# A change to a kernel

A Trainium2 kernel in raw Bass. Each change is traced through the code before it is run; then its result is given, and at the end why.

## The inputs

From the reference program:

~~~python
kernel_name = 'mk_conv_preact_d2_conv_nhwc384_r4_37ca4e'
~~~

The reference program's inputs, by name, type and shape:

~~~text
x: float32 [32, 56, 56, 96]
L0_conv_qkv_w: float32 [288, 96]
L0_conv_qkv_b: float32 [288]
L0_conv_proj_w: float32 [96, 96]
L0_conv_proj_b: float32 [96]
L0_conv_rel_table: float32 [169, 12]
~~~

## The kernel

This version passes the check below. Parts that the changes do not touch are left out, as marked.

~~~python
from contextlib import ExitStack
import numpy as np
import concourse.bass as bass
from concourse import mybir
F32 = mybir.dt.float32
BF16 = mybir.dt.bfloat16
ALU = mybir.AluOpType
ACT = mybir.ActivationFunctionType
AX = mybir.AxisListType
IMAGES, SIDE, C = 32, 56, 96
WIN, SHIFT, HEADS = 7, 3, 12
L = WIN * WIN
D = C // HEADS
UNITS = SIDE // WIN
PAIRS = SIDE // WIN // 2
STEPS = UNITS * PAIRS
TOK = UNITS * L
HQ = 4
HG = HEADS // HQ
HP = HEADS // 2
HALF = HEADS // 2 * L
SC = HEADS * L
VC = 2 * (D + 1)
GRP = 3
EPS = 1e-5
TINY = 1e-36
ROWS2 = 2 * SIDE
TILES = 4
GROUPS = SIDE // (2 * TILES)
GTOK = TILES * ROWS2
ALL_UNITS = IMAGES * UNITS
ALL_STEPS = IMAGES * STEPS
ALL_GROUPS = IMAGES * GROUPS
LOADS = UNITS
LOAD_AT, FILL_AT, STATS_AT, HIGH_AT, LOW_AT = -74, -46, -45, -24, -22
QK_AT, V_AT, O_AT, TURN_O_AT, PROJ_AT, X1_AT, X1_STATS_AT = -11, 0, 6, 7, 8, 9, 11
STAGE_AT = -6
Y_AT, WIDE_AT, DEEP_AT, RATIO_AT, OUT_AT, STORE_AT = 45, 46, 47, 48, 49, 50
NORM1 = dict(aggr=-17, mean=-16, dev=-15, var=-15, root=-14, scale=-13, bias=-13, fold=-12, fold_v=-2)
NORM2 = dict(aggr=38, mean=39, dev=40, var=40, root=41, scale=42, bias=42, fold=43)
FIRST_SLOT, END_SLOT = LOAD_AT, STEPS * (IMAGES - 1) + 4 * GROUPS + STORE_AT
K_ID, K_ROLL, K_BAND, K_GRP = 0, 128, 240, 336
K_MASK = 432
K_HALF = K_MASK + 4 * L
K_WIDE = K_HALF + 2
K_COUNT = K_WIDE + ROWS2
K_N = K_COUNT + ROWS2
def shape_constants():
    k = np.zeros((128, K_N), np.float32)
    k[:, K_ID:K_ID + 128] = np.eye(128)
    for j in range(2 * SIDE):
        k[j // SIDE * SIDE + (j % SIDE + SHIFT) % SIDE, K_ROLL + j] = 1
    for c in range(C):
        k[max(0, c - 10):min(C, c + 10), K_BAND + c] = 1
        k[c // GRP * GRP:(c // GRP + 1) * GRP, K_GRP + c] = 1.0 / GRP
    place = (np.arange(SIDE) + SHIFT) % SIDE
    near = (np.abs(place[:, None] - place[None, :]) <= 2).astype(np.float32)
    for h in range(2):
        rows = slice(SIDE * h, SIDE * h + SIDE)
        k[rows, K_WIDE + SIDE * h:K_WIDE + SIDE * h + SIDE] = near
        k[rows, K_COUNT + SIDE * h:K_COUNT + SIDE * h + SIDE] = near * near.sum(0)[None, :]
    t = np.arange(L)
    region = [t // WIN >= WIN - SHIFT, t % WIN >= WIN - SHIFT]
    for last_row in range(2):
        for last_col in range(2):
            for w in range(2):
                cut = np.zeros((L, L), bool)
                if last_row:
                    cut |= region[0][:, None] != region[0][None, :]
                if last_col and w == 1:
                    cut |= region[1][:, None] != region[1][None, :]
                at = K_MASK + (2 * last_row + last_col) * L
                k[64 * w:64 * w + L, at:at + L] = np.where(cut, -100.0, 0.0)
    for h in range(2):
        k[64 * h:64 * h + L, K_HALF + h] = 1
    return k
def units(s, at):
    k = s - at
    return [k // 4] if k % 4 == 0 and 0 <= k // 4 < ALL_UNITS else []
def images(s, at):
    k = s - at
    return [k // STEPS] if k % STEPS == 0 and 0 <= k // STEPS < IMAGES else []
def group_of(k):
    m, v = divmod(k - Y_AT // 4, UNITS)
    return GROUPS * m + v if 0 <= m < IMAGES and v < GROUPS else None
def groups(s, at):
    k = s - at
    if k % 4:
        return []
    g = group_of(k // 4 + Y_AT // 4)
    return [] if g is None else [g]
def steps(j):
    return [j] if 0 <= j < ALL_STEPS else []
def build(nc, x, wT, bias_row, pT, pb_row, flipped, consts, out):
    ctx = ExitStack()
    with ctx:
        def sb(name, shape, dt=F32):
            return ctx.enter_context(nc.sbuf_tensor(name, shape, dt))
        def psum(name, shape):
            return ctx.enter_context(nc.psum_tensor(name, shape, F32))
        def signal(name):
            return ctx.enter_context(nc.semaphore(name))
        K = sb("K", [128, K_N])
        ident = K[:, K_ID:K_ID + 128]
# ... lines 105 to 110 left out
        WT = sb("WT", [C + 1, 3 * C])
        W32 = sb("W32", [C + 1, 3 * C])
        WH = sb("WH", [C + 1, 3 * C], BF16)
        WL = sb("WL", [C + 1, 3 * C], BF16)
        PT = sb("PT", [C + 1, C])
        DG = sb("DG", [C + 1, C])
        table = [sb(f"table{i}", [128, SC]) for i in range(4)]
        tok_in = [sb(f"tok_in{i}", [2 * SIDE, 4, C]) for i in range(LOADS)]
        X = [sb(f"X{i}", [C, UNITS * TOK]) for i in range(2)]
        XH = sb("XH", [C + 1, UNITS * TOK + 16], BF16)
        XL = sb("XL", [C + 1, UNITS * TOK + 16], BF16)
        qn = [[sb(f"qn{p}{i}", [C, 2 * TOK], BF16) for i in range(2)] for p in "hl"]
        kn = [[sb(f"kn{p}{i}", [C, 2 * TOK], BF16) for i in range(2)] for p in "hl"]
        QS = [sb(f"QS{i}", [128, HG, 2 * TOK + 16], BF16) for i in range(2)]
        KS = sb("KS", [128, HG, 2 * TOK], BF16)
        KE = [sb(f"KE{i}", [128, HEADS, 2 * TOK], BF16) for i in range(2)]
        V = [sb(f"V{i}", [128, UNITS, HP, 2, D + 1]) for i in range(2)]
        T = [sb(f"T{i}", [128, HEADS, 64]) for i in range(4)]
        MX = [sb(f"MX{i}", [128, HEADS]) for i in range(4)]
        P32 = [sb(f"P32{i}", [128, HEADS, L]) for i in range(3)]
        bias_raw = P32[0][:, :, :].rearrange("p h k -> p (h k)").rearrange("p (k h) -> p k h", h=HEADS)
        rden = sb("rden", [128, PAIRS * HEADS])
        O = [sb(f"O{i}", [128, PAIRS, C]) for i in range(2)]
        OT = sb("OT", [C + 1, TOK])
        X1 = [sb(f"X1{i}", [C + 1, SIDE, SIDE]) for i in range(2)]
        Y = sb("Y", [ROWS2, TILES, C])
        SQ = sb("SQ", [ROWS2, TILES, C])
        wsq = sb("wsq", [C, GTOK])
        wy2 = sb("wy2", [C, GTOK])
        rd = sb("rd", [ROWS2, TILES * C])
        dent = sb("dent", [ROWS2, TILES * C])
        numt = sb("numt", [ROWS2, TILES * C])
        tok_out = [sb(f"tok_out{i}", [ROWS2, TILES, C]) for i in range(2)]
        stats = [sb(f"stats{i}", [C, UNITS, 6]) for i in range(2)]
        mv = [sb(f"mv{i}", [C, 2]) for i in range(2)]
        g = [sb(f"g{i}", [C, 14]) for i in range(2)]
# ... lines 147 to 151 left out
        bankA, bankB, bankC = (psum(f"pM{i}", [128, 512]) for i in range(3))
# ... lines 153 to 161 left out
        stored = [signal(f"stored{i}") for i in range(2)]
        xT_made = signal("xT_made")
        x_kept = signal("x_kept")
# ... lines 165 to 170 left out
        ql_made = signal("ql_made")
        kh_made = signal("kh_made")
        kl_made = signal("kl_made")
# ... lines 174 to 180 left out
        p_made = signal("p_made")
        pv_made = signal("pv_made")
        rden_made = signal("rden_made")
        o_made = signal("o_made")
        oT_made = signal("oT_made")
        o_kept = signal("o_kept")
        proj_made = signal("proj_made")
        x1_made = signal("x1_made")
        x1_stats = signal("x1_stats")
        norm_pe = [signal("norm1_pe"), signal("norm2_pe")]
        norm_dve = [signal("norm1_dve"), signal("norm2_dve")]
        norm_act = [signal("norm1_act"), signal("norm2_act")]
        PE_LINKS, ACT_LINKS, DVE_LINKS = 3, 2, (16, 12)
        y_made = signal("y_made")
        sq_kept = signal("sq_kept")
        y_kept = signal("y_kept")
        wsq_made = signal("wsq_made")
        wsq_kept = signal("wsq_kept")
        wy_made = signal("wy_made")
# ... lines 200 to 209 left out
        def win_order(ap):
            return ap.rearrange("c (w i j) -> c i w j", w=UNITS, i=WIN)
        def image_rows(first, h2, tiles):
            rows = [(first + h2 + 2 * t + SHIFT) % SIDE for t in range(tiles)]
            cut = [t for t in range(1, tiles) if rows[t] < rows[t - 1]]
            edges = [0] + cut + [tiles]
            return [(a, b - a, rows[a]) for a, b in zip(edges[:-1], edges[1:])]
        def unit_runs(u):
            return [(h2, run) for h2 in range(2) for run in image_rows(WIN * u, h2, 4 - h2)]
        def store_runs(v):
            return [(h2, run) for h2 in range(2) for run in image_rows(2 * TILES * v, h2, TILES)]
        def loads_before(U):
            return 16 * sum(len(unit_runs(u % UNITS)) for u in range(U % LOADS, U + 1, LOADS))
        def stores_before(G):
            return 16 + 32 * sum(len(store_runs(k % GROUPS)) for k in range(G % 2, G, 2))
        scores_operands = [KS, QS[0], QS[1], KE[0], KE[1]]
        block = ctx.enter_context(nc.Block())
        @block.sync
        def _(sp):
            def load(U):
                m, u = divmod(U, UNITS)
                if U >= LOADS:
                    sp.wait_ge(xT_made, U - LOADS + 1)
                for h2, (t, n, row) in unit_runs(u):
                    src = x[m][row:row + 2 * n - 1:2, :, :].rearrange("t w c -> w t c")
                    sp.dma_start(tok_in[U % LOADS][SIDE * h2:SIDE * h2 + SIDE, t:t + n, :], src
                                 ).then_inc(loaded[U % LOADS], 16)
            def stage(S):
                b = S % 2
                sp.wait_ge(kl_made, 2 * S + 2)
                if S:
                    sp.wait_ge(staged, 16 * (3 * HG + HQ) * S)
                for r, part in enumerate((0, 0, 1)):
                    for gq in range(HG):
                        sp.dma_start(KS[r:128:4, gq, :], kn[part][b][32 * gq:32 * gq + 32, :]
                                     ).then_inc(k_stacked, 16)
                sp.wait_ge(ql_made, 2 * S + 2)
                if S >= 2:
                    sp.wait_ge(scores_made, 2 * PAIRS * (S - 1))
                for r, part in enumerate((0, 1, 0)):
                    for gq in range(HG):
                        sp.dma_start(QS[b][r:128:4, gq, 0:2 * TOK], qn[part][b][32 * gq:32 * gq + 32, :]
                                     ).then_inc(staged, 16)
                sp.wait_ge(k_stacked, 16 * 3 * HG * (S + 1))
                for i in range(HQ):
                    rows = slice(32 * i, 32 * i + 32)
                    sp.dma_start(KE[b][rows, i::HQ, :], KS[rows, :, :]).then_inc(staged, 16)
            def store(G):
                m, v = divmod(G, GROUPS)
                sp.wait_ge(out_made, G + 1)
                for h2, (t, n, row) in store_runs(v):
                    dst = out[m][row:row + 2 * n - 1:2, :, :].rearrange("t w c -> w t c")
                    at, cut = SIDE * h2, SIDE - SHIFT
                    sp.dma_start(dst[SHIFT:, :, :], tok_out[G % 2][at:at + cut, t:t + n, :]
                                 ).then_inc(stored[G % 2], 16)
                    sp.dma_start(dst[0:SHIFT, :, :], tok_out[G % 2][at + cut:at + SIDE, t:t + n, :]
                                 ).then_inc(stored[G % 2], 16)
            sp.dma_start(K[:, :], consts).then_inc(consts_in, 16)
            for U in range(UNITS):
                load(U)
            sp.dma_start(WT[0:C, :], wT).then_inc(consts_in, 16)
            sp.dma_start(WT[C:C + 1, :], bias_row).then_inc(consts_in, 16)
            sp.dma_start(PT[0:C, :], pT).then_inc(consts_in, 16)
            sp.dma_start(PT[C:C + 1, :], pb_row).then_inc(consts_in, 16)
            for i in range(2):
                sp.dma_start(tok_out[i][0:1, 0, :], pb_row).then_inc(stored[i], 16)
            sp.wait_ge(pool_fills, 1)
            for q in range(L):
                i, j = q // WIN, q % WIN
                src = flipped[WIN - 1 - i:2 * WIN - 1 - i, WIN - 1 - j:2 * WIN - 1 - j, :]
                sp.dma_start(bias_raw[q:q + 65:64, :, :].rearrange("p (i j) h -> p i (j h)", i=WIN),
                             src.rearrange("(o i) j h -> o i (j h)", o=1).broadcast_to([2, WIN, WIN * HEADS])
                             ).then_inc(bias_in, 16)
            sp.wait_ge(dve_fills, len(scores_operands))
            for s in range(FIRST_SLOT, END_SLOT + 1):
                for U in units(s, LOAD_AT):
                    if U >= UNITS:
                        load(U)
                for U in units(s, STAGE_AT - 4):
                    if U % 2:
                        stage(U // 2)
                for G in groups(s, STORE_AT):
                    store(G)
            for i in range(2):
                sp.wait_ge(stored[i], stores_before(ALL_GROUPS + (ALL_GROUPS - i) % 2))
        @block.tensor
        def _(pe):
            def turn_x(U):
                pe.wait_ge(loaded[U % LOADS], loads_before(U))
                k = (4 * U + FILL_AT - 2) // 4
                G = group_of(k)
                if G is not None:
                    pe.wait_ge(y_kept, G + 1)
                elif k >= 0:
                    pe.wait_ge(v_kept, 2 * (k + 1))
                elif U:
                    pe.wait_ge(x_kept, U)
                for t in range(4):
                    n = 2 * SIDE if t < 3 else SIDE
                    mm = pe.transpose(bankA[0:C, 2 * SIDE * t:2 * SIDE * t + n], tok_in[U % LOADS][0:n, t, :],
                                      roll[0:n, 0:n])
                mm.then_inc(xT_made, 1)
            def project(dst, col, u, done):
                xs = slice(TOK * u, TOK * u + TOK)
                pe.matmul(dst[0:C, 0:TOK], WH[:, col:col + C], XH[:, xs], start=True, stop=False)
                pe.matmul(dst[0:C, 0:TOK], WH[:, col:col + C], XL[:, xs], start=False, stop=False)
                pe.matmul(dst[0:C, 0:TOK], WL[:, col:col + C], XH[:, xs], start=False, stop=True
                          ).then_inc(done, 1)
            def qk(U):
                m, u = divmod(U, UNITS)
                if u == 0:
                    pe.wait_ge(norm_dve[0], DVE_LINKS[0] * m + 14)
                pe.wait_ge(xl_made, U + 1)
                if U >= 5:
                    pe.wait_ge(x1_made, U - 4)
                elif U:
                    pe.wait_ge(ql_made, U)
                project(bankB, 0, u, q_made)
                G = group_of(U - 4)
                if G is not None:
                    pe.wait_ge(out_made, G + 1)
                elif U:
                    pe.wait_ge(kl_made, U)
                project(bankC, C, u, k_made)
            def values(U):
                m, u = divmod(U, UNITS)
                if u == 0:
                    pe.wait_ge(norm_dve[0], DVE_LINKS[0] * m + 16)
                pe.wait_ge(xl_made, min(U + 2, ALL_UNITS) if u < UNITS - 1 else U + 1)
                if U >= 2:
                    pe.wait_ge(o_kept, U - 1)
                else:
                    pe.wait_ge(x_kept, U + 12)
                for w in range(2):
                    for p in range(PAIRS):
                        at = TOK * u + L * (2 * p + w)
                        xh, xl = XH[:, at:at + 64], XL[:, at:at + 64]
                        col = (2 * p + w) * C // 2
                        for part, (lhs, rhs) in enumerate(((xh, WH), (xh, WL), (xl, WH))):
                            for h in range(2):
                                wv = rhs[:, 2 * C:3 * C].rearrange("c (a h d) -> c a h d", h=2, d=D)
                                mm = pe.matmul(bankA[64 * h:64 * h + 64, col:col + C // 2], lhs, wv[:, :, h, :],
                                               start=(part == 0), stop=(part == 2))
                mm.then_inc(v_made, 1)
            def scores(j):
                U, p = divmod(j, PAIRS)
                u = U % UNITS
                if j % (2 * PAIRS) == 0:
# ... lines 358 to 360 left out
                Q, E = QS[u // 2 % 2], KE[u // 2 % 2]
                for w in range(2):
                    at = TOK * (u % 2) + L * (2 * p + w)
                    for gq, h0, h1 in ((0, 0, 4), (1, 4, 6), (1, 6, 8), (2, 8, 12)):
                        bank, col = divmod(h0 * L, HALF)
                        mm = pe.matmul(pS[64 * w:64 * w + 64, bank, col:col + (h1 - h0) * L],
                                       Q[:, gq, at:at + 64], E[:, h0:h1, at:at + L], start=True, stop=True)
                mm.then_inc(scores_made, 1)
            def turn_scores(j):
                pe.wait_ge(shifted, j + 1)
                if j:
                    pe.wait_ge(p_made, j)
                for h in range(HP):
                    c, at = divmod(h, HP // 2)
                    mm = pe.transpose(pP[:, c, 128 * at:128 * at + 128], T[j % 4][:, 2 * h:2 * h + 2, :], ident)
                mm.then_inc(turned, 1)
            def times_v(j):
                U, p = divmod(j, PAIRS)
                pe.wait_ge(p_made, j + 1)
                if p == 0:
                    pe.wait_ge(v_kept, 2 * U + 2)
                    if U:
                        pe.wait_ge(o_made, U)
                for h in range(HP):
                    col = VC * (HP * p + h)
                    for w in range(2):
                        mm = pe.matmul(pO[64 * w:64 * w + L, col:col + VC], P32[j % 3][:, 2 * h + w, :],
                                       V[U % 2][:, 2 * p + w, h, :, :], start=True, stop=True)
                mm.then_inc(pv_made, 1)
            def turn_o(U):
                pe.wait_ge(o_made, U + 1)
                if U + 13 < ALL_UNITS:
                    pe.wait_ge(x_kept, U + 14)
                elif group_of(U + 1) is not None:
                    pe.wait_ge(y_kept, group_of(U + 1) + 1)
                elif U + 1 < ALL_UNITS:
                    pe.wait_ge(v_kept, 2 * (U + 2))
                for p in range(PAIRS):
                    mm = pe.transpose(bankA[0:C, 128 * p:128 * p + 128], O[U % 2][:, p, :], ident)
                mm.then_inc(oT_made, 1)
            def project_o(U):
                pe.wait_ge(o_kept, U + 1)
                G = group_of(U + 1)
                if G is not None:
                    pe.wait_ge(dent_made, G + 1)
                elif U + 4 < ALL_UNITS:
                    pe.wait_ge(ql_made, U + 5)
                pe.matmul(bankB[0:C, 0:TOK], PT[:, :], OT[:, :], start=True, stop=True).then_inc(proj_made, 1)
            def norm_mean(m, which):
                pe.wait_ge(norm_dve[which], DVE_LINKS[which] * m + 1)
                wait_for_statistics_bank(m, which, "mean")
                pe.matmul(bankA[0:C, 0:1], group, mv[which][:, 0:1], start=True, stop=True
                          ).then_inc(norm_pe[which], 1)
            def norm_variance(m, which):
                pe.wait_ge(norm_dve[which], DVE_LINKS[which] * m + 4)
                wait_for_statistics_bank(m, which, "var")
                pe.matmul(bankA[0:C, 0:1], group, g[which][:, V2:V2 + 1], start=True, stop=True
                          ).then_inc(norm_pe[which], 1)
            def norm_bias(m, which):
                pe.wait_ge(norm_dve[which], DVE_LINKS[which] * m + 10)
                wait_for_statistics_bank(m, which, "bias")
                if which:
                    pe.matmul(bankA[C:C + 1, 0:C], g[1][:, NB:NB + 1], ident[0:C, 0:C], start=True, stop=True
                              ).then_inc(norm_pe[1], 1)
                else:
                    pe.matmul(bankA[C:C + 1, 0:3 * C], g[0][:, NB:NB + 1], WT[0:C, :], start=True, stop=True
                              ).then_inc(norm_pe[0], 1)
            def wait_for_statistics_bank(m, which, link):
                s = STEPS * m + (NORM1, NORM2)[which][link]
                for U in units(s, V_AT):
                    pe.wait_ge(v_kept, 2 * U + 2)
                for G in groups(s, Y_AT):
                    pe.wait_ge(y_kept, G + 1)
                for U in units(s, FILL_AT):
                    pe.wait_ge(x_kept, U + 1)
                for U in units(s, TURN_O_AT):
                    pe.wait_ge(o_kept, U + 1)
            def wait_for_statistics(s):
                for which, at, reads in ((0, NORM1, (2, 5, 12)), (1, NORM2, (2, 5, 11))):
                    for link, read in zip(("mean", "var", "bias"), reads):
                        for m in images(s - 1, at[link]):
                            pe.wait_ge(norm_dve[which], DVE_LINKS[which] * m + read)
            def normalise(G):
                m, v = divmod(G, GROUPS)
                if v == 0:
                    pe.wait_ge(norm_dve[1], DVE_LINKS[1] * m + 12)
                k = (STEPS * m + 4 * v + Y_AT) // 4
                if k < ALL_UNITS:
                    pe.wait_ge(v_kept, 2 * (k + 1))
                elif k - 2 < ALL_UNITS:
                    pe.wait_ge(o_kept, k - 1)
                else:
                    pe.wait_ge(y_kept, G)
                for t in range(TILES):
                    row = 2 * (TILES * v + t)
                    mm = pe.matmul(bankA[0:ROWS2, C * t:C * t + C], X1[m % 2][:, row:row + 2, :], DG[:, :],
                                   start=True, stop=True)
                mm.then_inc(y_made, 1)
            def wide_squares(G):
                k = STEPS * (G // GROUPS) // 4 + G % GROUPS + Y_AT // 4
                pe.wait_ge(sq_kept, G + 1)
                if k + 3 < ALL_UNITS:
                    pe.wait_ge(ql_made, k + 4)
                elif k - 2 < ALL_UNITS:
                    pe.wait_ge(x1_made, k - 1)
                else:
                    pe.wait_ge(dent_made, G)
                for t in range(TILES):
                    mm = pe.matmul(bankB[0:C, ROWS2 * t:ROWS2 * t + ROWS2], SQ[:, t, :], wide_count,
                                   start=True, stop=True)
                mm.then_inc(wsq_made, 1)
            def wide_y(G):
                k = STEPS * (G // GROUPS) // 4 + G % GROUPS + Y_AT // 4
                pe.wait_ge(y_kept, G + 1)
                if k + 3 < ALL_UNITS:
                    pe.wait_ge(kl_made, k + 4)
                else:
                    pe.wait_ge(out_made, G)
                for t in range(TILES):
                    mm = pe.matmul(bankC[0:C, ROWS2 * t:ROWS2 * t + ROWS2], Y[:, t, :], wide,
                                   start=True, stop=True)
                mm.then_inc(wy_made, 1)
            def deep_squares(G):
                pe.wait_ge(wsq_kept, G + 1)
                for t in range(TILES):
                    mm = pe.matmul(bankB[0:ROWS2, C * t:C * t + C], wsq[:, ROWS2 * t:ROWS2 * t + ROWS2], band,
                                   start=True, stop=True)
                mm.then_inc(den_made, 1)
            def deep_y(G):
                pe.wait_ge(wy2_kept, G + 1)
                for t in range(TILES):
                    mm = pe.matmul(bankC[0:ROWS2, C * t:C * t + C], wy2[:, ROWS2 * t:ROWS2 * t + ROWS2], band,
                                   start=True, stop=True)
                mm.then_inc(num_made, 1)
            def turn_x1(G):
                m, v = divmod(G, GROUPS)
                pe.wait_ge(numt_made, G + 1)
                for t in range(TILES):
                    row = 2 * (TILES * v + t)
                    mm = pe.matmul(bankC[0:ROWS2, C * t:C * t + C], X1[m % 2][0:C, row:row + 2, :],
                                   ident[0:C, 0:C], start=True, stop=True)
                mm.then_inc(x1T_made, 1)
            pe.wait_ge(consts_in, 16 * 5)
            pe.wait_ge(dve_fills, len(scores_operands) + 1)
            for s in range(FIRST_SLOT, END_SLOT + 1):
                for j in steps(s + 1):
                    scores(j)
                for j in steps(s - 3):
                    times_v(j)
                wait_for_statistics(s)
                for U in units(s, V_AT):
                    values(U)
                for G in groups(s, Y_AT):
                    normalise(G)
                for U in units(s, FILL_AT):
                    turn_x(U)
                for U in units(s, TURN_O_AT):
# ... lines 518 to 540 left out
        def _(act):
            act.preload_act_table_set("natural_log_exp_and_others")
            def keep_x(U):
                m, u = divmod(U, UNITS)
                act.wait_ge(xT_made, U + 1)
                if U >= 2 * UNITS:
                    act.wait_ge(x1_made, U - 2 * UNITS + 1)
                src = bankA[0:C, 0:TOK].rearrange("c (i w j) -> c i w j", i=WIN, w=UNITS)
                act.activation(win_order(X[m % 2][:, TOK * u:TOK * u + TOK]), src, ACT.Copy).then_inc(x_kept, 1)
            def high_qk(U):
                b, s = U // 2 % 2, slice(TOK * (U % 2), TOK * (U % 2) + TOK)
                act.wait_ge(q_made, U + 1)
                if U >= 4:
                    act.wait_ge(staged, 16 * (3 * HG + HQ) * (U // 2 - 1))
                act.activation(qn[0][b][:, s], bankB[0:C, 0:TOK], ACT.Copy).then_inc(qh_made, 1)
                act.wait_ge(k_made, U + 1)
                act.activation(kn[0][b][:, s], bankC[0:C, 0:TOK], ACT.Copy).then_inc(kh_made, 1)
            def keep_v(U):
                act.wait_ge(v_made, U + 1)
                if U >= 2:
                    act.wait_ge(pv_made, PAIRS * (U - 1))
                for h in range(2):
                    ps = slice(64 * h, 64 * h + L)
                    act.activation(V[U % 2][ps, :, :, h, 0:D],
                                   bankA[ps, 0:PAIRS * C].rearrange("p (w a d) -> p w a d", w=UNITS, d=D), ACT.Copy
                                   ).then_inc(v_kept, 1)
            def exponentials(j):
                act.wait_ge(turned, j + 1)
                if j >= 3:
                    act.wait_ge(pv_made, j - 2)
                src = pP[:, :, 0:6 * 64].rearrange("p c (a q) -> p c a q", q=64)[:, :, :, 0:L]
                act.activation(P32[j % 3][:, :, :].rearrange("p (c a) q -> p c a q", c=2), src, ACT.Exp
                               ).then_inc(p_made, 1)
            def keep_o(U):
                act.wait_ge(oT_made, U + 1)
                if U:
                    act.wait_ge(proj_made, U)
                src = bankA[0:C, :].rearrange("c (a q) -> c a q", q=64)[:, :, 0:L]
                act.activation(OT[0:C, :].rearrange("c (a q) -> c a q", q=L), src, ACT.Copy
                               ).then_inc(o_kept, 1)
            def norm_root(m, which):
                gw = g[which]
                act.wait_ge(norm_dve[which], DVE_LINKS[which] * m + 5)
                act.activation(gw[:, LN:LN + 1], gw[:, VE:VE + 1], ACT.Ln).then_inc(norm_act[which], 1)
                act.wait_ge(norm_act[which], ACT_LINKS * m + 1)
                act.activation(gw[:, R0:R0 + 1], gw[:, LN:LN + 1], ACT.Exp, scale=-0.5).then_inc(norm_act[which], 1)
            def keep_y(G):
                src = bankA[0:ROWS2, 0:TILES * C].rearrange("p (t c) -> p t c", c=C)
                act.wait_ge(y_made, G + 1)
                if G:
                    act.wait_ge(wsq_made, G)
                act.activation(SQ[:, :, :], src, ACT.Square).then_inc(sq_kept, 1)
                if G:
                    act.wait_ge(wy_made, G)
                act.activation(Y[:, :, :], src, ACT.Copy).then_inc(y_kept, 1)
            def keep_wide(G):
                act.wait_ge(wsq_made, G + 1)
                if G:
                    act.wait_ge(den_made, G)
                act.activation(wsq[:, :], bankB[0:C, 0:GTOK], ACT.Copy).then_inc(wsq_kept, 1)
                act.wait_ge(wy_made, G + 1)
                if G:
                    act.wait_ge(num_made, G)
                act.activation(wy2[:, :], bankC[0:C, 0:GTOK], ACT.Square).then_inc(wy2_kept, 1)
            def invert(G):
                act.wait_ge(den_made, G + 1)
                if G:
                    act.wait_ge(numt_made, G)
                act.activation(rd[:, :], bankB[0:ROWS2, 0:TILES * C], ACT.Ln, bias=tiny[0:ROWS2, 0:1]
                               ).then_inc(ln_made, 1)
                act.wait_ge(ln_made, G + 1)
                act.activation(rd[:, :], rd[:, :], ACT.Exp, scale=-1.0).then_inc(rd_made, 1)
            act.wait_ge(ones_ended, 1)
            act.wait_ge(dve_setup, 1)
# ... lines 615 to 636 left out
        def _(dve):
            def add_bias(j):
                U, p = divmod(j, PAIRS)
                dve.wait_ge(scores_made, j + 1)
                if j >= 4:
                    dve.wait_ge(turned, j - 3)
                tab = table[2 * (U % UNITS == UNITS - 1) + (p == PAIRS - 1)]
                dve.tensor_tensor(T[j % 4][:, :, 0:L].rearrange("p (b h) k -> p b h k", b=2),
                                  pS[:, :, 0:HALF].rearrange("p b (h k) -> p b h k", k=L),
                                  tab[:, :].rearrange("p (b h k) -> p b h k", b=2, k=L), ALU.add
                                  ).then_inc(biased, 1)
            def maximum(j):
                dve.wait_ge(biased, j + 1)
                dve.tensor_reduce(MX[j % 4][:, :], T[j % 4][:, :, 0:L],
                                  AX.X, ALU.max).then_inc(maxed, 1)
            def low_q(U):
                b, s = U // 2 % 2, slice(TOK * (U % 2), TOK * (U % 2) + TOK)
                dve.wait_ge(qh_made, U + 1)
                dve.tensor_tensor(qn[1][b][:, s], bankB[0:C, 0:TOK], qn[0][b][:, s], ALU.subtract
                                  ).then_inc(ql_made, 1)
            def low_k(U):
                b, s = U // 2 % 2, slice(TOK * (U % 2), TOK * (U % 2) + TOK)
                dve.wait_ge(kh_made, U + 1)
                dve.tensor_tensor(kn[1][b][:, s], bankC[0:C, 0:TOK], kn[0][b][:, s], ALU.subtract
                                  ).then_inc(kl_made, 1)
            got = pO[:, 0:PAIRS * HP * VC].rearrange("p (a d) -> p a d", d=D + 1)
            def invert_sums(U):
                dve.wait_ge(pv_made, PAIRS * U + PAIRS)
                if U:
                    dve.wait_ge(o_made, U)
                dve.reciprocal(rden[:, :], got[:, :, D]).then_inc(rden_made, 1)
            def divide_o(U):
                dve.wait_ge(rden_made, U + 1)
                if U >= 2:
                    dve.wait_ge(oT_made, U - 1)
                dve.tensor_tensor(O[U % 2][:, :, :].rearrange("p a (h d) -> p (a h) d", d=D), got[:, :, 0:D],
                                  rden[:, :].unsqueeze(2).broadcast_to([128, PAIRS * HEADS, D]), ALU.mult
                                  ).then_inc(o_made, 1)
            def add_residual(U):
                m, u = divmod(U, UNITS)
                dve.wait_ge(proj_made, U + 1)
                if m >= 2:
                    dve.wait_ge(x1T_made, GROUPS * (m - 2) + min(u, GROUPS - 1) + 1)
                dst = X1[m % 2][0:C, WIN * u:WIN * u + WIN, :].rearrange("c i (w j) -> c i w j", j=WIN)
                src = bankB[0:C, 0:TOK].rearrange("c (w i j) -> c i w j", w=UNITS, i=WIN)
                dve.tensor_tensor(dst, src, win_order(X[m % 2][:, TOK * u:TOK * u + TOK]), ALU.add
                                  ).then_inc(x1_made, 1)
            def stats_of_x1(U):
                m, u = divmod(U, UNITS)
                dve.wait_ge(x1_made, U + 1)
                dve.bn_stats(stats[1][:, u, :],
                             X1[m % 2][0:C, WIN * u:WIN * u + WIN, :].rearrange("c i w -> c (i w)")
                             ).then_inc(x1_stats, 1)
            def stats_of_x(U):
                m, u = divmod(U, UNITS)
                dve.wait_ge(x_kept, U + 1)
                dve.bn_stats(stats[0][:, u, :], X[m % 2][:, TOK * u:TOK * u + TOK]).then_inc(x_stats, 1)
            def norm_link(m, which, k, ins):
                ins.then_inc(norm_dve[which], 1)
                dve.wait_ge(norm_dve[which], DVE_LINKS[which] * m + k)
            def norm_mean(m, which):
                dve.wait_ge((x_stats, x1_stats)[which], UNITS * (m + 1))
                norm_link(m, which, 1, dve.bn_aggr(mv[which][:, :], stats[which][:, :, :].rearrange("c u s -> c (u s)")))
            def norm_deviation(m, which):
                gw, mw = g[which], mv[which]
                dve.wait_ge(norm_pe[which], PE_LINKS * m + 1)
                norm_link(m, which, 2, dve.tensor_copy(gw[:, MEAN:MEAN + 1], bankA[0:C, 0:1]))
                norm_link(m, which, 3, dve.tensor_tensor(gw[:, DEV:DEV + 1], mw[:, 0:1], gw[:, MEAN:MEAN + 1],
                                                         ALU.subtract))
                norm_link(m, which, 4, dve.scalar_tensor_tensor(
                    out=gw[:, V2:V2 + 1], in0=gw[:, DEV:DEV + 1], scalar=gw[:, DEV:DEV + 1], in1=mw[:, 1:2],
                    op0=ALU.mult, op1=ALU.add))
            def norm_variance(m, which):
                dve.wait_ge(norm_pe[which], PE_LINKS * m + 2)
                norm_link(m, which, 5, dve.tensor_scalar(g[which][:, VE:VE + 1], bankA[0:C, 0:1], EPS,
                                                         None, ALU.add))
            def norm_scale(m, which):
                gw = g[which]
                def col(i):
                    return gw[:, i:i + 1]
# ... lines 717 to 725 left out
            def fold_qk(m):
                qk = slice(0, 2 * C)
                dve.wait_ge(norm_pe[0], PE_LINKS * m + 3)
                norm_link(m, 0, 12, dve.tensor_tensor(W32[C:C + 1, :], bankA[C:C + 1, 0:3 * C], WT[C:C + 1, :],
                                                      ALU.add))
                if m:
                    dve.wait_ge(k_made, UNITS * m)
                norm_link(m, 0, 13, dve.tensor_copy(WH[:, qk], W32[:, qk]))
                norm_link(m, 0, 14, dve.tensor_tensor(WL[:, qk], W32[:, qk], WH[:, qk], ALU.subtract))
            def fold_v(m):
                of_v = slice(2 * C, 3 * C)
                if m:
                    dve.wait_ge(v_made, UNITS * m)
                norm_link(m, 0, 15, dve.tensor_copy(WH[:, of_v], W32[:, of_v]))
                norm_link(m, 0, 16, dve.tensor_tensor(WL[:, of_v], W32[:, of_v], WH[:, of_v], ALU.subtract))
            def fold_norm2(m):
                dve.wait_ge(norm_pe[1], PE_LINKS * m + 3)
                if m:
                    dve.wait_ge(y_made, GROUPS * m)
                norm_link(m, 1, 11, dve.tensor_copy(DG[C:C + 1, :], bankA[C:C + 1, 0:C]))
                norm_link(m, 1, 12, dve.tensor_scalar(DG[0:C, :], ident[0:C, 0:C], g[1][:, RS:RS + 1], None, ALU.mult))
            def scale_squares(G):
                dve.wait_ge(rd_made, G + 1)
                if G:
                    dve.wait_ge(ratio_made, G)
                dve.scalar_tensor_tensor(out=dent[:, :], in0=bankB[0:ROWS2, 0:TILES * C], scalar=TINY,
                                         in1=rd[:, :], op0=ALU.add, op1=ALU.mult).then_inc(dent_made, 1)
            def scale_boxes(G):
                dve.wait_ge(num_made, G + 1)
                if G:
                    dve.wait_ge(out_made, G)
                dve.scalar_tensor_tensor(out=numt[:, :], in0=bankC[0:ROWS2, 0:TILES * C], scalar=TINY,
                                         in1=rd[:, :], op0=ALU.add, op1=ALU.mult).then_inc(numt_made, 1)
            def ratio(G):
                dve.wait_ge(dent_made, G + 1)
                dve.wait_ge(numt_made, G + 1)
                dve.scalar_tensor_tensor(out=numt[:, :], in0=dent[:, :], scalar=-2.0, in1=numt[:, :],
                                         op0=ALU.add, op1=ALU.mult).then_inc(ratio_made, 1)
            def result(G):
                dve.wait_ge(x1T_made, G + 1)
                dve.wait_ge(ratio_made, G + 1)
                dve.wait_ge(stored[G % 2], stores_before(G))
                dve.tensor_tensor(tok_out[G % 2][:, :, :].rearrange("p t c -> p (t c)"),
                                  bankC[0:ROWS2, 0:TILES * C], numt[:, :], ALU.subtract).then_inc(out_made, 1)
            def setup_link(k, ins):
                ins.then_inc(dve_setup, 1)
                dve.wait_ge(dve_setup, k)
            def make_tables():
                dve.wait_ge(bias_in, 16 * L)
                setup_link(5, dve.tensor_copy(table[0][:, :].rearrange("p (h k) -> p h k", h=HEADS),
                                              bias_raw[:, :, :].rearrange("p k h -> p h k")))
                for i, t in enumerate((3, 2, 1, 0)):
                    mask = K[:, K_MASK + L * t:K_MASK + L * t + L].unsqueeze(1).broadcast_to([128, HEADS, L])
                    setup_link(6 + i, dve.tensor_tensor(
                        table[t][:, :].rearrange("p (h k) -> p h k", h=HEADS),
                        table[0][:, :].rearrange("p (h k) -> p h k", h=HEADS), mask, ALU.add))
            for t in scores_operands:
                dve.memset(t[tuple([slice(None)] * len(t.shape))], 0.0).then_inc(dve_fills, 1)
            dve.memset(pO[:, :], 1.0).then_inc(dve_fills, 1)
            dve.wait_ge(consts_in, 16 * 5)
# ... lines 786 to 846 left out
        def _(pool):
            def high_x(U):
                m, u = divmod(U, UNITS)
                s = slice(TOK * u, TOK * u + TOK)
                pool.wait_ge(x_kept, U + 1)
                if m:
                    pool.wait_ge(v_made, U - UNITS + 1)
                pool.tensor_copy(XH[0:C, s], X[m % 2][:, s]).then_inc(xh_made, 1)
            def low_x(U):
                m, u = divmod(U, UNITS)
                s = slice(TOK * u, TOK * u + TOK)
                pool.wait_ge(xh_made, U + 1)
                pool.tensor_tensor(XL[0:C, s], X[m % 2][:, s], XH[0:C, s], ALU.subtract).then_inc(xl_made, 1)
            def shift(j):
                pool.wait_ge(maxed, j + 1)
                t = T[j % 4][:, :, 0:L]
                pool.tensor_tensor(t, t, MX[j % 4][:, :].unsqueeze(2).broadcast_to([128, HEADS, L]),
                                   ALU.subtract).then_inc(shifted, 1)
            zero = [P32[0], XL, V[0], V[1], T[0], T[1], T[2], T[3], O[0], O[1]]
            one = [XH, OT, X1[0], X1[1]]
            for t in zero:
                pool.memset(t[tuple([slice(None)] * len(t.shape))], 0.0).then_inc(pool_fills, 1)
            for t in one:
                pool.memset(t[tuple([slice(None)] * len(t.shape))], 1.0).then_inc(pool_fills, 1)
            pool.wait_ge(pool_fills, len(zero) + len(one))
            pool.memset(XH[0:C, UNITS * TOK:], 0.0).then_inc(ones_ended, 1)
            for s in range(FIRST_SLOT, END_SLOT + 1):
                for j in steps(s + 1):
                    shift(j)
                for U in units(s, HIGH_AT):
                    high_x(U)
                for U in units(s, LOW_AT):
                    low_x(U)
def kernel(x, L0_conv_qkv_w, L0_conv_qkv_b, L0_conv_proj_w, L0_conv_proj_b, L0_conv_rel_table):
    import concourse.bacc as bacc
    from concourse.bass_utils import run_bass_kernel_spmd
    side = 2 * WIN - 1
    arrays = {
        "x": np.ascontiguousarray(x),
        "wT": np.ascontiguousarray(np.asarray(L0_conv_qkv_w).T),
        "bias_row": np.ascontiguousarray(np.asarray(L0_conv_qkv_b).reshape(1, 3 * C)),
        "pT": np.ascontiguousarray(np.asarray(L0_conv_proj_w).T),
        "pb_row": np.ascontiguousarray(np.asarray(L0_conv_proj_b).reshape(1, C)),
        "flipped": np.ascontiguousarray(np.asarray(L0_conv_rel_table).reshape(side, side, HEADS)[::-1, ::-1]),
        "consts": shape_constants(),
    }
    nc = bacc.Bacc("TRN2", target_bir_lowering=False, num_devices=1)
    args = [nc.dram_tensor(k, a.shape, mybir.dt.from_np(a.dtype), kind="ExternalInput").ap()
            for k, a in arrays.items()]
    out = nc.dram_tensor("out", (IMAGES, SIDE, SIDE, C), F32, kind="ExternalOutput").ap()
    build(nc, *args, out)
    r = run_bass_kernel_spmd(nc, [arrays], core_ids=[0])
    return r.results[0]["out"]
~~~

## The check

Each version is built for the chip and then run in the instruction-level simulator with its race detector on. The run must end, and the outputs must be finite and agree with the reference within bounds. A version can fail by a data race, a semaphore race, a deadlock, NaN or inf, wrong values, a read of memory that it has not written, or a refusal by the build. The simulator fills memory that was never written with NaN and refuses most reads of bytes that still belong to an earlier tile. The race detector takes semaphore waits and drains, with what follows from them, as order. Queue order serves between TensorE's matmuls and transposes, except in the row-tile case below; on another engine it does not order a compute instruction's write after an earlier compute instruction's read, whatever the distance. It also counts as data races, when nothing orders them, two engines on one PSUM bank and 32-partition quadrant, reads included; two matmuls from different row tiles of one tiling mode into one bank and quadrant; and two Pool instructions in which different Q7 cores both read or both write the same 16 partitions, the cores being counted from each operand's start partition. A wait on an engine's compute instruction covers its earlier compute instructions. Most reads of SBUF or PSUM bytes last written under another tensor's name are refused, padding included.

## Change 1, to the kernel above

~~~diff
--- before.py
+++ after.py
@@ -32,11 +32,12 @@
 ALL_STEPS = IMAGES * STEPS
 ALL_GROUPS = IMAGES * GROUPS
 LOADS = UNITS
-LOAD_AT, FILL_AT, STATS_AT, HIGH_AT, LOW_AT = -74, -46, -45, -24, -22
-QK_AT, V_AT, O_AT, TURN_O_AT, PROJ_AT, X1_AT, X1_STATS_AT = -11, 0, 6, 7, 8, 9, 11
-STAGE_AT = -6
+LOAD_AT, FILL_AT, STATS_AT, HIGH_AT, LOW_AT = -78, -50, -49, -28, -26
+QK_AT, V_AT, O_AT, TURN_O_AT, PROJ_AT, X1_AT, X1_STATS_AT = -15, 0, 6, 7, 8, 9, 11
+STAGE_AT = -10
+QK_AHEAD, X_AHEAD = (1 - QK_AT) // 4, (2 - FILL_AT) // 4
 Y_AT, WIDE_AT, DEEP_AT, RATIO_AT, OUT_AT, STORE_AT = 45, 46, 47, 48, 49, 50
-NORM1 = dict(aggr=-17, mean=-16, dev=-15, var=-15, root=-14, scale=-13, bias=-13, fold=-12, fold_v=-2)
+NORM1 = dict(aggr=-21, mean=-20, dev=-19, var=-19, root=-18, scale=-17, bias=-17, fold=-16, fold_v=-2)
 NORM2 = dict(aggr=38, mean=39, dev=40, var=40, root=41, scale=42, bias=42, fold=43)
 FIRST_SLOT, END_SLOT = LOAD_AT, STEPS * (IMAGES - 1) + 4 * GROUPS + STORE_AT
 K_ID, K_ROLL, K_BAND, K_GRP = 0, 128, 240, 336
@@ -53,7 +54,7 @@
     for c in range(C):
         k[max(0, c - 10):min(C, c + 10), K_BAND + c] = 1
         k[c // GRP * GRP:(c // GRP + 1) * GRP, K_GRP + c] = 1.0 / GRP
-    place = (np.arange(SIDE) + SHIFT) % SIDE
+    place = np.arange(SIDE)
     near = (np.abs(place[:, None] - place[None, :]) <= 2).astype(np.float32)
     for h in range(2):
         rows = slice(SIDE * h, SIDE * h + SIDE)
@@ -132,7 +133,7 @@
         rden = sb("rden", [128, PAIRS * HEADS])
         O = [sb(f"O{i}", [128, PAIRS, C]) for i in range(2)]
         OT = sb("OT", [C + 1, TOK])
-        X1 = [sb(f"X1{i}", [C + 1, SIDE, SIDE]) for i in range(2)]
+        X1 = [sb(f"X1{i}", [C + 1, SIDE * SIDE + 8]) for i in range(2)]
         Y = sb("Y", [ROWS2, TILES, C])
         SQ = sb("SQ", [ROWS2, TILES, C])
         wsq = sb("wsq", [C, GTOK])
@@ -187,6 +188,7 @@
         proj_made = signal("proj_made")
         x1_made = signal("x1_made")
         x1_stats = signal("x1_stats")
+        wrapped = signal("wrapped")
         norm_pe = [signal("norm1_pe"), signal("norm2_pe")]
         norm_dve = [signal("norm1_dve"), signal("norm2_dve")]
         norm_act = [signal("norm1_act"), signal("norm2_act")]
@@ -221,7 +223,7 @@
         def loads_before(U):
             return 16 * sum(len(unit_runs(u % UNITS)) for u in range(U % LOADS, U + 1, LOADS))
         def stores_before(G):
-            return 16 + 32 * sum(len(store_runs(k % GROUPS)) for k in range(G % 2, G, 2))
+            return 16 + 16 * sum(len(store_runs(k % GROUPS)) for k in range(G % 2, G, 2))
         scores_operands = [KS, QS[0], QS[1], KE[0], KE[1]]
         block = ctx.enter_context(nc.Block())
         @block.sync
@@ -259,10 +261,7 @@
                 sp.wait_ge(out_made, G + 1)
                 for h2, (t, n, row) in store_runs(v):
                     dst = out[m][row:row + 2 * n - 1:2, :, :].rearrange("t w c -> w t c")
-                    at, cut = SIDE * h2, SIDE - SHIFT
-                    sp.dma_start(dst[SHIFT:, :, :], tok_out[G % 2][at:at + cut, t:t + n, :]
-                                 ).then_inc(stored[G % 2], 16)
-                    sp.dma_start(dst[0:SHIFT, :, :], tok_out[G % 2][at + cut:at + SIDE, t:t + n, :]
+                    sp.dma_start(dst, tok_out[G % 2][SIDE * h2:SIDE * h2 + SIDE, t:t + n, :]
                                  ).then_inc(stored[G % 2], 16)
             sp.dma_start(K[:, :], consts).then_inc(consts_in, 16)
             for U in range(UNITS):
@@ -296,7 +295,7 @@
         def _(pe):
             def turn_x(U):
                 pe.wait_ge(loaded[U % LOADS], loads_before(U))
-                k = (4 * U + FILL_AT - 2) // 4
+                k = U - X_AHEAD
                 G = group_of(k)
                 if G is not None:
                     pe.wait_ge(y_kept, G + 1)
@@ -320,12 +319,12 @@
                 if u == 0:
                     pe.wait_ge(norm_dve[0], DVE_LINKS[0] * m + 14)
                 pe.wait_ge(xl_made, U + 1)
-                if U >= 5:
-                    pe.wait_ge(x1_made, U - 4)
+                if U >= QK_AHEAD + 2:
+                    pe.wait_ge(x1_made, U - QK_AHEAD - 1)
                 elif U:
                     pe.wait_ge(ql_made, U)
                 project(bankB, 0, u, q_made)
-                G = group_of(U - 4)
+                G = group_of(U - QK_AHEAD - 1)
                 if G is not None:
                     pe.wait_ge(out_made, G + 1)
                 elif U:
@@ -339,7 +338,7 @@
                 if U >= 2:
                     pe.wait_ge(o_kept, U - 1)
                 else:
-                    pe.wait_ge(x_kept, U + 12)
+                    pe.wait_ge(x_kept, U + X_AHEAD)
                 for w in range(2):
                     for p in range(PAIRS):
                         at = TOK * u + L * (2 * p + w)
@@ -389,8 +388,8 @@
                 mm.then_inc(pv_made, 1)
             def turn_o(U):
                 pe.wait_ge(o_made, U + 1)
-                if U + 13 < ALL_UNITS:
-                    pe.wait_ge(x_kept, U + 14)
+                if U + 1 + X_AHEAD < ALL_UNITS:
+                    pe.wait_ge(x_kept, U + 2 + X_AHEAD)
                 elif group_of(U + 1) is not None:
                     pe.wait_ge(y_kept, group_of(U + 1) + 1)
                 elif U + 1 < ALL_UNITS:
@@ -403,8 +402,8 @@
                 G = group_of(U + 1)
                 if G is not None:
                     pe.wait_ge(dent_made, G + 1)
-                elif U + 4 < ALL_UNITS:
-                    pe.wait_ge(ql_made, U + 5)
+                elif U + 1 + QK_AHEAD < ALL_UNITS:
+                    pe.wait_ge(ql_made, U + 2 + QK_AHEAD)
                 pe.matmul(bankB[0:C, 0:TOK], PT[:, :], OT[:, :], start=True, stop=True).then_inc(proj_made, 1)
             def norm_mean(m, which):
                 pe.wait_ge(norm_dve[which], DVE_LINKS[which] * m + 1)
@@ -444,6 +443,7 @@
                 m, v = divmod(G, GROUPS)
                 if v == 0:
                     pe.wait_ge(norm_dve[1], DVE_LINKS[1] * m + 12)
+                    pe.wait_ge(wrapped, (UNITS + 1) * (m + 1))
                 k = (STEPS * m + 4 * v + Y_AT) // 4
                 if k < ALL_UNITS:
                     pe.wait_ge(v_kept, 2 * (k + 1))
@@ -452,15 +452,15 @@
                 else:
                     pe.wait_ge(y_kept, G)
                 for t in range(TILES):
-                    row = 2 * (TILES * v + t)
-                    mm = pe.matmul(bankA[0:ROWS2, C * t:C * t + C], X1[m % 2][:, row:row + 2, :], DG[:, :],
+                    at = ROWS2 * (TILES * v + t)
+                    mm = pe.matmul(bankA[0:ROWS2, C * t:C * t + C], X1[m % 2][:, at:at + ROWS2], DG[:, :],
                                    start=True, stop=True)
                 mm.then_inc(y_made, 1)
             def wide_squares(G):
                 k = STEPS * (G // GROUPS) // 4 + G % GROUPS + Y_AT // 4
                 pe.wait_ge(sq_kept, G + 1)
-                if k + 3 < ALL_UNITS:
-                    pe.wait_ge(ql_made, k + 4)
+                if k + QK_AHEAD < ALL_UNITS:
+                    pe.wait_ge(ql_made, k + QK_AHEAD + 1)
                 elif k - 2 < ALL_UNITS:
                     pe.wait_ge(x1_made, k - 1)
                 else:
@@ -472,8 +472,8 @@
             def wide_y(G):
                 k = STEPS * (G // GROUPS) // 4 + G % GROUPS + Y_AT // 4
                 pe.wait_ge(y_kept, G + 1)
-                if k + 3 < ALL_UNITS:
-                    pe.wait_ge(kl_made, k + 4)
+                if k + QK_AHEAD < ALL_UNITS:
+                    pe.wait_ge(kl_made, k + QK_AHEAD + 1)
                 else:
                     pe.wait_ge(out_made, G)
                 for t in range(TILES):
@@ -496,9 +496,9 @@
                 m, v = divmod(G, GROUPS)
                 pe.wait_ge(numt_made, G + 1)
                 for t in range(TILES):
-                    row = 2 * (TILES * v + t)
-                    mm = pe.matmul(bankC[0:ROWS2, C * t:C * t + C], X1[m % 2][0:C, row:row + 2, :],
-                                   ident[0:C, 0:C], start=True, stop=True)
+                    at = ROWS2 * (TILES * v + t)
+                    mm = pe.transpose(bankC[0:ROWS2, C * t:C * t + C], X1[m % 2][0:C, at:at + ROWS2],
+                                      ident[0:C, 0:C])
                 mm.then_inc(x1T_made, 1)
             pe.wait_ge(consts_in, 16 * 5)
             pe.wait_ge(dve_fills, len(scores_operands) + 1)
@@ -677,15 +677,14 @@
                 dve.wait_ge(proj_made, U + 1)
                 if m >= 2:
                     dve.wait_ge(x1T_made, GROUPS * (m - 2) + min(u, GROUPS - 1) + 1)
-                dst = X1[m % 2][0:C, WIN * u:WIN * u + WIN, :].rearrange("c i (w j) -> c i w j", j=WIN)
+                dst = X1[m % 2][0:C, TOK * u + SHIFT:TOK * u + SHIFT + TOK].rearrange("c (i w j) -> c i w j", i=WIN, j=WIN)
                 src = bankB[0:C, 0:TOK].rearrange("c (w i j) -> c i w j", w=UNITS, i=WIN)
                 dve.tensor_tensor(dst, src, win_order(X[m % 2][:, TOK * u:TOK * u + TOK]), ALU.add
                                   ).then_inc(x1_made, 1)
             def stats_of_x1(U):
                 m, u = divmod(U, UNITS)
                 dve.wait_ge(x1_made, U + 1)
-                dve.bn_stats(stats[1][:, u, :],
-                             X1[m % 2][0:C, WIN * u:WIN * u + WIN, :].rearrange("c i w -> c (i w)")
+                dve.bn_stats(stats[1][:, u, :], X1[m % 2][0:C, TOK * u + SHIFT:TOK * u + SHIFT + TOK]
                              ).then_inc(x1_stats, 1)
             def stats_of_x(U):
                 m, u = divmod(U, UNITS)
@@ -857,6 +856,21 @@
                 s = slice(TOK * u, TOK * u + TOK)
                 pool.wait_ge(xh_made, U + 1)
                 pool.tensor_tensor(XL[0:C, s], X[m % 2][:, s], XH[0:C, s], ALU.subtract).then_inc(xl_made, 1)
+            def wrap(U):
+                m, u = divmod(U, UNITS)
+                of_row = X1[m % 2][0:C, 0:SIDE * SIDE].rearrange("c (r w) -> c r w", w=SIDE)
+                after = X1[m % 2][0:C, SIDE:SIDE + SIDE * SIDE - SIDE].rearrange("c (r w) -> c r w", w=SIDE)
+                pool.wait_ge(x1_stats, U + 1)
+                if U:
+                    pool.wait_ge(wrapped, (UNITS + 1) * m + u)
+                n = WIN if u < UNITS - 1 else WIN - 1
+                pool.tensor_copy(of_row[:, WIN * u:WIN * u + n, 0:SHIFT], after[:, WIN * u:WIN * u + n, 0:SHIFT]
+                                 ).then_inc(wrapped, 1)
+                if n < WIN:
+                    end = SIDE * SIDE
+                    pool.wait_ge(wrapped, (UNITS + 1) * m + UNITS)
+                    pool.tensor_copy(X1[m % 2][0:C, end - SIDE:end - SIDE + SHIFT], X1[m % 2][0:C, end:end + SHIFT]
+                                     ).then_inc(wrapped, 1)
             def shift(j):
                 pool.wait_ge(maxed, j + 1)
                 t = T[j % 4][:, :, 0:L]
@@ -877,6 +891,12 @@
                     high_x(U)
                 for U in units(s, LOW_AT):
                     low_x(U)
+                for U in units(s, X1_STATS_AT + 1):
+                    if U % UNITS < UNITS - 1:
+                        wrap(U)
+                for U in units(s, X1_AT + 1):
+                    if U % UNITS == UNITS - 1:
+                        wrap(U)
 def kernel(x, L0_conv_qkv_w, L0_conv_qkv_b, L0_conv_proj_w, L0_conv_proj_b, L0_conv_rel_table):
     import concourse.bacc as bacc
     from concourse.bass_utils import run_bass_kernel_spmd
~~~

### Trace

1. Hunks in order.
- Constants: LOAD, FILL, STATS, HIGH, LOW, QK, STAGE and NORM1 (except `fold_v`) move 4 slots earlier. `QK_AHEAD` = 16//4 = 4, `X_AHEAD` = 52//4 = 13.
- `place`: the band constants take unrolled column order.
- `X1`: flat, 3136+8 columns.
- New semaphore `wrapped`.
- `stores_before`, `store`: one DMA per run; `stored`, `tok_out`.
- `turn_x`, `qk`, `values`, `turn_o`, `project_o`, `wide_*`: wait counts on bankA/B/C.
- `normalise`: waits `wrapped`, flat read. `turn_x1`: transpose into bankC.
- `add_residual`, `stats_of_x1`: X1 offset by 3.
- `wrap` on Pool, at slot 4U+12, or 4U+10 for u=7.

2. Parametrised counts. The old constants give QK_AHEAD = 12//4 = 3 and X_AHEAD = 48//4 = 12. With those, the formulas give back U-4, U+12, U+14, U+5 and k+4. In the new schedule `turn_x(U)` sits at slot 4U-50, and `values(U-13)` at 4U-52 is the previous bankA user. `turn_o(U)` at 4U+7 follows `turn_x(U+14)` at 4U+6 and waits `x_kept` U+15. `qk(U)` at 4U-15 follows `project_o(U-6)` at 4U-16 and waits `x1_made` U-5. All of these match.

3. Layout. Rolled token (r, j) lands at 56r+3+j, so flat column j+3 is the image column. For j = 53..55 it spills to columns 0..2 of row r+1. `wrap` copies `after[r]` (flat 56(r+1)+0:3) to `of_row[r]`. For u=7, six rows are copied, then 3136:3139 goes to 3080:3083; 3139 ≤ 3144. The ones row C is not touched. The store and `place` agree with unrolled columns.

4. Overlap inside one `wrap` copy. Source rows are r+1 and destination rows are r, so ascending order reads each spill before it is overwritten. Across units, `wrap(u+1)` overwrites row 7u+7 after `wrap(u)` read it, ordered by `pool.wait_ge(wrapped, 9m+u)`. For u=0, m≥1 the count 9m is the full previous image. `bn_stats` reads are covered by the wait on `x1_stats` U+1. `add_residual(U+1)` writes from 392(u+1)+3 on, which is disjoint from columns 0..2 of that row. The counts are 7+2 = 9 per image, which matches `normalise`.

5. Is `wrap` for u=7 issued too early? It sits at Pool slot 4U+10 and waits `x1_stats` U+1, which by the constant is issued at DVE slot 4U+11. For m=0, U=7, Pool blocks in slot 38 after `shift(39)` and `low_x`. The question is whether DVE needs later Pool work before reaching `stats_of_x1(7)`. DVE's `add_bias(j)` needs `turned` j-3, hence `shifted` j-3. `scores(j)` is issued at slot j-1 and `shift(j)` at slot j-1, so around slot 39 the `turned` wait of `add_bias(41)` needs only `shift(37)`. `scores(40)` is on PE at slot 39, behind `times_v(35)` and `turn_scores`. If `turn_scores` lags so that `times_v(s-3)` has its exponentials, PE in slot 38 needs shifts up to about 37..39, which are done.

6. NORM2 `aggr`=38 contradicts the constant. `norm_mean(m,1)` on DVE waits `x1_stats` ≥ 8(m+1) at slot 32m+38, while unit 7's statistics would come at 28+11 = 39 on the same queue, a self-deadlock. The passing code therefore must issue the last unit's statistics by slot 38 (X1_AT+1 = 28+10). The new Pool loop mirrors that with its special case. The DVE loop is left out, so this rests on the printed constants; the concern of step 5 falls away.

7. `keep_x(U)` overwrites `X[m%2]`. It now runs near slot 4U-50/-49 and waits `x1_made` U-15, which is `add_residual(U-16)` at slot 4U-64+9 = 4U-55. That is earlier, so there is no cycle. `high_x(U)` at 4U-28 waits `v_made` U-7, which is `values(U-8)` at 4U-32, and the last reader with overhang, `values(U-9)`, is earlier still. `qk(U-8)` precedes it on PE. `values(U)` needs `xl_made` U+2, from `low_x(U+1)` at 4U-22. `qk(U)` at 4U-15 follows `low_x(U)` at 4U-26. All are met.

8. W32, WH, WL. `fold_qk(m)` at 32m-16 waits `k_made` 8m, from `qk(8m-1)` at 32m-19. It writes all of row C of `W32`, including the v part. `fold_v(m-1)` read it at 32m-34, followed by a link wait. `fold_v(m)` at 32m-2 still follows. NORM1 `aggr` at 32m-21 needs `stats_of_x(8m+7)` at 32m+28-49 = 32m-21, the same relation as before (-17, -45). `stats[0]` is rewritten by unit 8(m+1) at 32m-17, after the aggregate, also as before. `norm_scale` is partly left out.

9. The `norm_dve[0]` link order: fold -16, fold_v -2, next aggr +11. It is still monotone. The statistics matmuls at -20, -19, -17 keep their residue mod 4. `wait_for_statistics_bank` is computed from slots, so it follows the shift.

10. Staging. `stage(S)` for U=2S+1 is issued at SP slot 4U-14 = 8S-10. The old slot was 8S-6. It waits `scores_made` 8(S-1), the last being `scores(8S-9)` at PE slot 8S-10. `qk(2S+1)` is at 8S-11. `scores(8S-9)` needs only `stage(S-2)`, so the wait is reachable. `QS[b]` and `KE[b]` were last read by pair S-2, steps up to 8S-9, so the wait covers them.

11. Is `staged` still free of ambiguity? The wait in `scores` is left out. `stage(S+1)` first waits for `staged` = 16·13·(S+1), the full count, before issuing more, so a reader's count cannot be filled by later DMAs. `high_qk(U)` at about 4U-15 waits `staged` 208(U//2-1), which is `stage(U//2-2)` complete. For U=2S that is stage S-2, at slot 8S-26, and stage S-1 at 8S-18 may be in flight. SP itself waited that exact value before issuing further increments, and the relative timing between QK and STAGE is unchanged.

12. SP order. `store(G)` at slot 32m+4v+50 waits `out_made`. Only loads and stages moved earlier, past stores. `load(U)` at 4U-78 waits `xT_made` U-7, from `turn_x(U-8)` at 4U-82. `result(G)` waits `stored` for G-2, issued 8 or more slots earlier. `stores_before` = 16+16·runs matches one DMA per run.

13. X1 reuse. `add_residual` for image m waits `x1T_made` up to group min(u,6). Unit u writes flat [392u+3, 392u+395); group v covers [448v, 448v+448), and 392u+394 < 448(u+1), so it is covered. For u=7 all groups are covered. Pool's wraps of image m-2 precede `normalise` through `wrapped`, then `turn_x1` on PE, then `x1T_made`. Wrap writes follow `x1_stats`, hence `add_residual`. `wrap(u)` writes from 392u, in groups ≤ u. `turn_x1` reads after `normalise` of the same image in PE order.

14. bankC in `qk`: with `group_of(U-5)` = G, `result(G)` is at 4(U-5)+5 = 4U-15, the same slot relation as before. With None, the wait is `kl_made` U. `wide_y` with k at slot 4k+2 follows `qk(k+4)` at 4k+1. At the start, `turn_x` for k<0 waits `x_kept`. The transpose has an fp32 [96,112] input, identity [96,96] and fp32 output [112,96], the same form as `turn_x`.

15. Pool operands of `wrap` both start at partition 0 with 96 partitions, so each core keeps its own partitions. Neighbours `shift` and `low_x` touch other tensors. X1 was fully set by the memset under its own name.

16. No certain fault is found. The riskiest new access is the overlapping in-place Pool copy of step 4, which is correct in ascending order or when read before write, with `wrapped` ordering the units. The slot-38 wait depends on the DVE loop that is left out. The forecast is a pass.

Verdict before the run: it passes the check (chance of passing: 66 in 100).

### Result

The version passed the check. It also gave the right result on a Trainium2 chip.

## Why change 1 passed

A near version failed with a data race:

~~~text
RaceCondition: Single-core race (core 0)
WRITE(X10) without proper synchronization with prior op READ(X10) which is Pool instruction #98, but this WRITE is only synchronized with Pool instructions through #97.
Prior Instruction I-88983 :  PL TensorCopy wait:S[x1_stats]>=7 out=[dt.float32@X10_set+2352:[[3144, 96], [56, 7], [1, 3]]] in=[dt.float32@X10_set+2408:[[3144, 96], [56, 7], [1, 3]]]  update:S[wrapped]++1
Current Instruction I-88991 :  PL TensorCopy wait:S[x1_stats]>=8 out=[dt.float32@X10_set+2744:[[3144, 96], [56, 6], [1, 3]]] in=[dt.float32@X10_set+2800:[[3144, 96], [56, 6], [1, 3]]]  update:S[wrapped]++1
~~~

From that version to this one:

~~~diff
--- before.py
+++ after.py
@@ -862,4 +862,6 @@
                 after = X1[m % 2][0:C, SIDE:SIDE + SIDE * SIDE - SIDE].rearrange("c (r w) -> c r w", w=SIDE)
                 pool.wait_ge(x1_stats, U + 1)
+                if U:
+                    pool.wait_ge(wrapped, (UNITS + 1) * m + u)
                 n = WIN if u < UNITS - 1 else WIN - 1
                 pool.tensor_copy(of_row[:, WIN * u:WIN * u + n, 0:SHIFT], after[:, WIN * u:WIN * u + n, 0:SHIFT]
@@ -867,4 +869,5 @@
                 if n < WIN:
                     end = SIDE * SIDE
+                    pool.wait_ge(wrapped, (UNITS + 1) * m + UNITS)
                     pool.tensor_copy(X1[m % 2][0:C, end - SIDE:end - SIDE + SHIFT], X1[m % 2][0:C, end:end + SHIFT]
                                      ).then_inc(wrapped, 1)
~~~

The change is most exposed in `wrap`. Each Pool copy after the first of an image overwrites columns of `X1` that the copy before it read.

In the near version's message, I-88983 is unit 6 (`x1_stats>=7`). It reads 7 rows from +2408 in steps of 56, the last at 2408+6·56 = 2744. I-88991 is unit 7 and writes its first row at +2744. Its only wait was on `x1_stats`, a VectorE count that says nothing of the earlier Pool read.

The rule comes from the check's description and the message: outside TensorE, queue order does not order a compute instruction's write after an earlier compute instruction's read.

`pool.wait_ge(wrapped, (UNITS + 1) * m + u)` asks for 7 here. The copy of unit 6 supplies that increment, so its read is complete before the write.

The second wait, `(UNITS + 1) * m + UNITS` = 8, closes the same pattern at the end of the image. I-88991 reads 2800+5·56 = 3080, and the last copy writes 3080:3083. A version lacking only this wait was not run.

`normalise` waits for 7+2 = 9 increments per image. Whether the near version would go wrong on a chip was not run.

The trace in hindsight. The forecast was right. Step 4 decided it: it found the overwrite of row 7u+7 and quoted the `wrapped` wait. It never named the second wait, which guards 3080:3083.

False steps:
- Step 2, `values(U-13)` "is the previous bankA user": where `group_of(U-13)` exists, `normalise` at 4U-51 lies between, covered by `y_kept`.
- Step 12, "8 or more slots earlier": `store(G-2)` at 42+4v against `result(G)` at 49+4v is 7.

Steps 5, 6, 8 and 11 rested on left-out lines, and step 4 assumed an element order inside one copy. The pass shows no deadlock at slot 38, and the chip run gave right values with the overlapping copy.

To carry over. When a change adds a chain of in-place copies on one engine other than TensorE, compute each copy's first and last read and write offsets. Check that a wait or an explicit drain orders a copy overwriting what the previous one read after that copy (here, a wait on that copy's own semaphore increment), including the special case at the end.
